# A change to a kernel

A Trainium2 kernel in raw Bass. Each change is traced through the code before it is run; then its result is given, and at the end why.

## The inputs

The reference program's inputs, by name, type and shape:

~~~text
L0_attn_hidden_states: float32 [8, 512, 128]
L0_attn_norm_w: float32 [128]
L0_attn_in_proj_w: float32 [128, 5152]
L0_attn_conv_w: float32 [3072, 4]
L0_attn_conv_b: float32 [3072]
L0_attn_dt_bias: float32 [32]
L0_attn_A_log: float32 [32]
L0_attn_D: float32 [32]
L0_attn_gate_norm_w: float32 [2048]
L0_attn_out_proj_w: float32 [2048, 128]
L0_ffn_ln1_g: float32 [128]
L0_ffn_ln1_b: float32 [128]
L0_ffn_w1: float32 [512, 128]
L0_ffn_b1: float32 [512]
L0_ffn_ln2_g: float32 [512]
L0_ffn_ln2_b: float32 [512]
L0_ffn_w2: float32 [128, 512]
L0_ffn_b2: float32 [128]
~~~

## The kernel

This version passes the check below. Parts that the changes do not touch are left out, as marked.

~~~python
from contextlib import ExitStack
import concourse.bass as bass
from concourse import mybir
F32 = mybir.dt.float32
F32R = mybir.dt.float32r
BF16 = mybir.dt.bfloat16
ALU = mybir.AluOpType
ACT = mybir.ActivationFunctionType
AX_X = mybir.AxisListType.X
P = 128
NB, S, DM = 8, 512, 128
H, HP, G, NS, KW = 32, 64, 8, 64, 4
DI = H * HP
CH = S // P
NCH = NB * CH
UNITS, R = G // 2, 4
SLOTS = UNITS * R
TILES = 10
CONVS = 6
HID = 512
HT = HID // P
EPS = 1e-5
MAGIC = 1.5 * 2.0 ** 23
Z0, X0, B0, C0, DT0 = 0, DI, 2 * DI, 2 * DI + G * NS, 2 * DI + 2 * G * NS
DPROJ = DT0 + H
PLAN = [[2, 3], [0, 1], [4], [5]]
CONV_ORDER = [(q, t) for q in range(UNITS) for r in range(R) for t in PLAN[r]]
NCONV = len(CONV_ORDER)
def tap_numbers():
    found, n = {}, 0
    for q in range(UNITS):
        for r in range(R):
            for shift in range(1, KW):
                for t in PLAN[r]:
                    found[q, t, shift] = n
                    n += 1
    return found
TAP = tap_numbers()
NTAP = len(TAP)
LAG_SSD, LAG_M, LAG_STATE, LAG_Y, LAG_SUM, LAG_VAR, LAG_FACTOR, LAG_NORM, LAG_OUT = 4, 5, 6, 7, 8, 12, 13, 14, 15
QUANT_SLOT = 7
XN_SLOT = 8
XO_SLOT = LAG_OUT
def back(b, n, lag):
    m = n - lag
    while m < 0:
        b, m = b - 1, m + SLOTS
    if isinstance(b, int) and not 0 <= b < NB:
        return None
    return b, m
def following(b):
    return None if isinstance(b, int) and b + 1 >= NB else b + 1
# ... lines 53 to 70 left out
MISC = misc_plan()
PROJ = [(4 * q + r, t) for q in range(UNITS) for r in range(R) for t in PLAN[r] + ["z"]]
assert len(PROJ) % 2 == 0
def proj_position(n, t):
    return PROJ.index((n, t))
assert len(MISC) % 2 == 0
def build(nc, hid_in, norm_w, in_w, conv_w, conv_b, dt_bias, a_log, d_skip, gnorm_w, out_w,
          ln1_g, ln1_b, w1, b1, ln2_g, ln2_b, w2, b2, out):
    ctx = ExitStack()
    with ctx:
        def sb(name, shape, dt=F32):
            return ctx.enter_context(nc.sbuf_tensor(name, shape, dt))
        def pb(name, shape, dt=F32):
            return ctx.enter_context(nc.psum_tensor(name, shape, dt))
        def sem(name):
            return ctx.enter_context(nc.semaphore(name))
# ... lines 87 to 117 left out
        xn_dram = nc.dram_tensor("xn_scratch", (P, NCH, DM), F32, kind="Internal").ap()
        res_dram = nc.dram_tensor("residual_scratch", (P, NCH, DM), F32, kind="Internal").ap()
        x1_dram = nc.dram_tensor("x1_scratch", (P, NCH, DM), F32, kind="Internal").ap()
# ... lines 121 to 124 left out
        conv = sb("conv", [P, 4, S])
# ... lines 126 to 128 left out
        cbs = sb("cbs", [P, 2, S])
# ... lines 130 to 136 left out
        gated = sb("gated", [P, 2, R, S])
# ... lines 138 to 144 left out
        def xn_of(ring, b):
            return ring[:, bass.ds(b % 2, 1), :].rearrange("p a s -> p (a s)")
        def chan_of(q, t):
            return 0 if t == 0 else 1 + (CONVS - 1) * (q % 2) + t - 1
        bank = [pb(f"bank{i}", [P, S]) for i in range(8)]
# ... lines 150 to 154 left out
        gflat = gated[:, :, :, :].rearrange("p a b s -> p (a b s)")
# ... lines 156 to 202 left out
        x1_stored = sem("x1_stored")
# ... lines 204 to 236 left out
        out_copied = sem("out_copied")
        xo_ready = sem("xo_ready")
        x1_done = sem("x1_done")
        pr_scan = sem("pr_scan")
        dt_aux = sem("dt_aux")
        out_step = sem("out_step")
        f_loaded = [sem("f_loaded_even"), sem("f_loaded_odd")]
        f_xstats = sem("f_xstats")
        f_xaggr = sem("f_xaggr")
        f_xeps = sem("f_xeps")
        f_xr = sem("f_xr")
        f_xn = sem("f_xn")
        f_xb = sem("f_xb")
        f_t = sem("f_t")
        f_tcopy = sem("f_tcopy")
        f_mm1 = sem("f_mm1")
        f_h = sem("f_h")
        f_gelu = sem("f_gelu")
        f_hstats = sem("f_hstats")
        f_haggr = sem("f_haggr")
        f_heps = sem("f_heps")
        f_hr = sem("f_hr")
        f_nrm = sem("f_nrm")
        f_nt = sem("f_nt")
        f_ntcopy = sem("f_ntcopy")
        f_mm2 = sem("f_mm2")
        f_out = sem("f_out")
        f_stored = [sem("f_stored_even"), sem("f_stored_odd")]
        b_load = sem("b_load")
        q_load = sem("q_load")
        q_ones = sem("q_ones")
        q_abs = sem("q_abs")
        q_tot = sem("q_tot")
        q_step = sem("q_step")
        q_t = sem("q_t")
        q_copied = sem("q_copied")
        def after(eng, s, per, b, i):
            if isinstance(b, int) and b * per + i + 1 <= 0:
                return
            eng.wait_ge(s, b * per + (i + 1))
        def raw_t(i):
            return work[:, 1024 * i:1024 * i + 1024].rearrange("p (c d) -> p c d", d=DM)
        qw, qt = conv[:, 0:2, :], conv[:, 2:4, :]
        ones = xn_stage[:, 0, :]
        qs = xn_stage[:, 1, :]
        fx = gated[:, 0, 0:2, :].rearrange("p a (c d) -> p a c d", d=DM)
        fxb = gated[:, 0, 2:4, :].rearrange("p a (c d) -> p a c d", d=DM)
        fo = gated[:, 1, 0:2, :].rearrange("p a (c d) -> p a c d", d=DM)
        fxn = xdt[:, 0, :].rearrange("p (c d) -> p c d", d=DM)
        fxt = xdt[:, 1, :]
        bias1 = xdt[:, 2, :]
        bias2 = xdt[:, 3, 0:DM]
        fh = gate[:, :, :]
        fge = lm[:, :, :, :].rearrange("p (k a) b s -> p k (a b) s", k=2)
        fnt = cdec[:, :, :]
        fst = sq[:, :]
        bn_x = fst[:, 0:6 * CH].rearrange("p (c k) -> p c k", k=6)
        mv_x = fst[:, 32:32 + 2 * CH].rearrange("p (c k) -> p c k", k=2)
        ve_x, r_x = fst[:, 48:48 + CH], fst[:, 64:64 + CH]
        bn_h = fst[:, 128:128 + 6 * CH].rearrange("p (c k) -> p c k", k=6)
        mv_h = fst[:, 160:160 + 2 * CH].rearrange("p (c k) -> p c k", k=2)
        ve_h, r_h = fst[:, 176:176 + CH], fst[:, 192:192 + CH]
        h_bank = (bank[1], bank[2], bank[6], bank[7])
        def ffn_steps(step, loop):
            for i in range(-1, 2):
                step(i, i % 2, i // 2)
            with loop(1, NB // 2 - 1) as k:
                step(k * 2, 0, k)
                step(k * 2 + 1, 1, k)
            for i in range(NB - 2, NB + 2):
                step(i, i % 2, i // 2)
        def there(i, shift):
            return not isinstance(i, int) or 0 <= i + shift < NB
        def reach(eng, s, value, per, more=0):
            if isinstance(value, int) and value * per + more <= 0:
                return
            eng.wait_ge(s, value * per + more)
        def tile_sources(q):
            found = []
            bsrc = raw_w2[:, P * q:P * q + P]
            csrc = raw_w2[:, G * NS + P * q:G * NS + P * q + P]
            found.append((0, (bsrc, lambda w: w[:, q, 0, :])))
            found.append((1, (csrc, lambda w: w[:, q, 1, :])))
            for t0, at in ((2, X0), (CONVS, Z0)):
                src = raw_w[:, at + 512 * q:at + 512 * q + 512].rearrange("p (a r d) -> p r a d", a=2, r=R)
                found.append((t0, (src, lambda w, t0=t0: w[:, q, t0:t0 + R, :].rearrange("p r (a d) -> p r a d", a=2))))
            return found
        NSMALL = 3 + 2 * UNITS * 4 + 4 + 4
        def misc_position(kind, n, k=0):
            return [j for j, x in enumerate(MISC) if x[0] == n and x[1] == kind][k]
        def misc_of(kind, n, k=0):
            return misc_bank[misc_position(kind, n, k) % 2][:, :]
        block = ctx.enter_context(nc.Block())
        @block.sync
        def _(sp):
# ... lines 332 to 336 left out
            with nc.allow_non_contiguous_dma(reason="small parameters"):
                sp.dma_start(nw[:, :], norm_w.rearrange("(p o) -> p o", o=1)).then_inc(small_loaded, 16)
                sp.dma_start(dtb[:, :], dt_bias.rearrange("(o h) -> o h", o=1).broadcast_to([P, H])).then_inc(small_loaded, 16)
                sp.dma_start(alog[:, :], a_log.rearrange("(o h) -> o h", o=1).broadcast_to([P, H])).then_inc(small_loaded, 16)
                for a in range(2):
                    half = slice(HP * a, HP * a + HP)
                    for q in range(UNITS):
# ... lines 344 to 349 left out
                        sp.dma_start(dskip[half, R * q:R * q + R],
                                     d_skip.rearrange("(q a r) -> q a r", q=UNITS, a=2)[q, a:a + 1].broadcast_to([HP, R])).then_inc(small_loaded, 16)
                for t, at in ((0, DI), (1, DI + G * NS)):
                    sp.dma_start(cw[:, :, t, :], conv_w[at:at + G * NS].rearrange("(q p) k -> p q k", p=P)).then_inc(small_loaded, 16)
# ... lines 354 to 360 left out
                for q in range(UNITS):
                    sp.dma_start(w_out[HP * a:HP * a + HP, R * q:R * q + R, :], src[:, q]).then_inc(wo_loaded, 16)
            for i in range(4):
                sp.wait_ge(resid, i + 1)
                sp.dma_start(res_dram[:, 8 * i:8 * i + 8, :], xg[i]).then_inc(res_stored, 16)
                sp.wait_ge(xn_done, i + 1)
                sp.dma_start(xn_dram[:, 8 * i:8 * i + 8, :], xc[i]).then_inc(xn_stored, 16)
            sp.wait_ge(res_stored, 64)
            sp.wait_ge(xn_stored, 64)
            def batch(b):
                if following(b) is not None:
                    sp.wait_ge(xnt_ready, b + 1)
                    sp.dma_start(xn_stage[:, :, :], xn_dram[:, bass.ds((b + 1) * CH, CH), :]).then_inc(staged, 16)
                if not (isinstance(b, int) and b == 0):
                    sp.wait_ge(x1_done, b)
                    sp.dma_start(x1_dram[:, bass.ds((b - 1) * CH, CH), :], r_stage[:, :, :]).then_inc(x1_stored, 16)
                    sp.wait_ge(x1_stored, b * 16)
                if not (isinstance(b, int) and b == NB):
                    sp.dma_start(r_stage[:, :, :], res_dram[:, bass.ds(b * CH, CH), :]).then_inc(res_loaded, 16)
            batch(0)
            with sp.Fori(1, NB - 1) as b:
                batch(b)
            batch(NB - 1)
            sp.wait_ge(silu_done, NB * NCONV)
            sp.dma_start(qw[:, 0, :].rearrange("p (t d) -> p t d", d=DM), w1.rearrange("(t p) d -> p t d", p=P)).then_inc(q_load, 16)
            sp.dma_start(qw[:, 1, :], w2).then_inc(q_load, 16)
            batch(NB)
            sp.dma_start(bias1[:, :], b1.rearrange("(o h) -> o h", o=1).broadcast_to([P, HID])).then_inc(b_load, 16)
            sp.dma_start(bias2[:, :], b2.rearrange("(o h) -> o h", o=1).broadcast_to([P, DM])).then_inc(b_load, 16)
            out_v = out.rearrange("b (c p) d -> b p c d", p=P)
            def store(j, par):
                sp.wait_ge(f_out, j + 1)
                sp.dma_start(out_v[bass.ds(j, 1)].rearrange("b p c d -> p (b c) d"), fo[:, par, :, :]).then_inc(f_stored[par], 16)
            def step(i, par, k):
                if there(i, 1):
                    reach(sp, f_xn, i, CH)
                    reach(sp, f_xb, i, 1)
                    sp.dma_start(fx[:, 1 - par, :, :], x1_dram[:, bass.ds((i + 1) * CH, CH), :]).then_inc(f_loaded[1 - par], 16)
                if there(i, -2):
                    store(i - 2, par)
            ffn_steps(step, sp.Fori)
            for par in range(2):
                sp.wait_ge(f_stored[par], 16 * (NB // 2))
        @block.gpsimd
        def _(gp):
            gp.memset(ident4[:, :], 0.0).then_inc(consts, 1)
            gp.memset(ident_b[:, :], 0.0).then_inc(consts, 1)
            gp.memset(sel[:, :, :], 0.0).then_inc(consts, 1)
            gp.memset(neghalf[:, :], -0.5).then_inc(consts, 1)
            gp.memset(inv_dm[:, :], 1.0 / DM).then_inc(consts, 1)
            gp.memset(eps_c[:, :], EPS).then_inc(consts, 1)
            gp.memset(one_c[:, :], 1.0).then_inc(consts, 1)
            gp.memset(zeros, 0.0).then_inc(consts, 1)
            gp.memset(blockones[:, :], 0.0).then_inc(consts, 1)
            gp.memset(hbd[:, :, :, :], 0.0).then_inc(consts, 1)
            gp.wait_ge(consts, 10)
            gp.affine_select(out=ident_b[:, :], in_=ident_b[:, :], compare_op=ALU.not_equal, fill=1.0, base=0,
                             pattern=[[-1, P]], channel_multiplier=1).then_inc(consts, 1)
            i4 = ident4[:, :].rearrange("p (c i) -> p c i", c=CH)
            gp.affine_select(out=i4, in_=i4, compare_op=ALU.not_equal, fill=1.0, base=0,
                             pattern=[[0, CH], [-1, P]], channel_multiplier=1).then_inc(consts, 1)
            for k in range(3):
                gp.wait_ge(consts, 12 + UNITS * k)
                part = sel[32 * k:32 * k + 32, :, :]
                part = part.rearrange("k (q r) (a c) -> k q r a c", r=R, a=2)
                for q in range(UNITS):
                    gp.affine_select(out=part[:, q], in_=part[:, q], compare_op=ALU.not_equal, fill=1.0, base=-8 * q,
                                     pattern=[[-1, R], [-4, 2], [0, P]], channel_multiplier=1).then_inc(consts, 1)
            for a in range(2):
                gp.wait_ge(consts, 12 + 3 * UNITS + a)
                gp.memset(blockones[HP * a:HP * a + HP, a:a + 1], 1.0).then_inc(consts, 1)
            gp.wait_ge(consts, 26)
            def rsqrt_chain(s, n0, vsum, r1, r2, rr, width):
                inv, eps, exponent = inv_dm[:, 0:width], eps_c[:, 0:width], neghalf[:, 0:width]
                gp.tensor_tensor(r2, vsum, inv, ALU.mult).then_inc(s, 1)
                gp.wait_ge(s, n0 + 1)
                gp.tensor_tensor(r1, r2, eps, ALU.add).then_inc(s, 1)
                gp.wait_ge(s, n0 + 2)
                gp.tensor_tensor(r1, r1, exponent, ALU.pow).then_inc(s, 1)
# ... lines 440 to 443 left out
                gp.wait_ge(s, n0 + 5)
                gp.tensor_tensor(r2, r2, eps, ALU.add).then_inc(s, 1)
                gp.wait_ge(s, n0 + 6)
                gp.tensor_tensor(r2, r2, exponent, ALU.pow).then_inc(s, 1)
# ... lines 448 to 454 left out
            for i in range(4):
                gp.wait_ge(t_done, i + 1)
                gp.tensor_tensor(xg[i], xg[i], raw_t(i), ALU.add).then_inc(resid, 1)
            gp.wait_ge(pr_split, 5)
            gp.wait_ge(xnlo, NB)
            def slot(b, n):
                q, r = divmod(n, R)
                if back(b, n, LAG_NORM) is not None:
                    bb, m = back(b, n, LAG_NORM)
                    v = m // R
                    after(gp, rbc_copied, UNITS, bb, v)
                    after(gp, sq_done, SLOTS, bb, m)
                    gp.tensor_tensor(gated[:, v % 2, m % R, :], gated[:, v % 2, m % R, :], rbs[:, :], ALU.mult).then_inc(normed, 1)
                ssd = back(b, n, LAG_M)
                if ssd is not None:
                    bb, m = ssd
                    mq, mr = divmod(m, R)
                    after(gp, xdt_done, SLOTS, bb, m)
                    after(gp, scanned, 2 * SLOTS, bb, 2 * m + 1)
                    after(gp, s_ready, SLOTS, bb, m - 2)
                    for a in range(2):
                        ldec = (lm[:, mr, a, :].rearrange("p (c i) -> p c i", c=CH)[:, 0:CH - 1, P - 1:P]
                                .broadcast_to([P, CH - 1, HP]))
                        gp.tensor_tensor(xw[:, mr % 2, :, HP * a:HP * a + HP],
                                         xdt[:, mr, :].rearrange("p (c d) -> p c d", c=CH)[:, 0:CH - 1, HP * a:HP * a + HP],
                                         ldec, ALU.mult).then_inc(xw_done, 1)
                    after(gp, cb_copied, 2 * UNITS, bb, 2 * mq + 1)
                    after(gp, xw_done, 2 * SLOTS, bb, 2 * m + 1)
                    gp.tensor_tensor(lm[:, mr, :, :], lm[:, mr, :, :], cbs[:, :, :], ALU.mult).then_inc(m_done, 1)
                yy = back(b, n, LAG_SUM)
                if yy is not None and yy[1] % R > 0:
                    bb, m = yy
                    after(gp, sq_done, SLOTS, bb, m)
                    after(gp, ssum_step, 3 * UNITS, bb, 3 * (m // R) + m % R - 2)
                    gp.tensor_tensor(ssum[:, m // R % 2, :], ssum[:, m // R % 2, :], sq[:, :], ALU.add).then_inc(ssum_step, 1)
                if r == 0 and back(b, n, LAG_VAR) is not None:
                    bb, m = back(b, n, LAG_VAR)
                    v = m // R
                    after(gp, var_copied, UNITS, bb, v)
                    after(gp, rexp_done, UNITS, bb, v - 1)
                    gp.tensor_tensor(rtok[:, :], vtok[:, :], neghalf[:, 0:2 * CH], ALU.pow).then_inc(rstd_done, 1)
            for n in range(SLOTS):
                slot(0, n)
            with gp.Fori(1, NB - 1) as b:
                for n in range(SLOTS):
                    slot(b, n)
            for b in (NB - 1, NB):
                for n in range(SLOTS):
                    slot(b, n)
            gp.wait_ge(xo_ready, NB)
            gp.wait_ge(b_load, 32)
            def step(i, par, k):
                if there(i, 1):
                    reach(gp, f_xaggr, i, CH, 2 * CH)
                    gp.tensor_tensor(ve_x, mv_x[:, :, 1], eps_c[:, 0:CH], ALU.add).then_inc(f_xeps, 1)
                    reach(gp, f_xeps, i, 1, 2)
                    reach(gp, f_xn, i, CH, CH)
                    gp.tensor_tensor(r_x, ve_x, neghalf[:, 0:CH], ALU.pow).then_inc(f_xr, 1)
                if there(i, -1):
                    reach(gp, f_haggr, i, CH)
                    gp.tensor_tensor(ve_h, mv_h[:, :, 1], eps_c[:, 0:CH], ALU.add).then_inc(f_heps, 1)
                    reach(gp, f_heps, i, 1)
                    reach(gp, f_nrm, i, CH, -CH)
                    gp.tensor_tensor(r_h, ve_h, neghalf[:, 0:CH], ALU.pow).then_inc(f_hr, 1)
                if there(i, 0):
                    reach(gp, f_loaded[par], k, 16, 16)
                    reach(gp, f_out, i, 1, -1)
                    gp.tensor_tensor(fxb[:, par, :, :], fx[:, par, :, :],
                                     bias2[:, :].unsqueeze(1).broadcast_to([P, CH, DM]), ALU.add).then_inc(f_xb, 1)
            ffn_steps(step, gp.Fori)
        @block.scalar
        def _(act):
            for i in range(4):
                act.wait_ge(cent, i + 1)
                act.activation(raw_t(i), xc[i], ACT.Square).then_inc(sqd, 1)
            act.wait_ge(w_norm, 1)
            act.activation(wdt_hi[:, :], raw_w2[:, DT0 - 4096:DT0 - 4096 + H], ACT.Copy).then_inc(w_split_dt, 1)
            act.wait_ge(w_norm, 2)
            for q in range(UNITS):
                for t0, src in tile_sources(q):
                    act.activation(src[1](w_hi), src[0], ACT.Copy).then_inc(whi, 1)
            for b in range(NB):
                act.wait_ge(xn_t, b + 1)
                if b >= 2:
                    act.wait_ge(dt_mm, b - 1)
                act.activation(xn_hi[:, b % 2, :], bank[b % 2][:, :], ACT.Copy).then_inc(xnhi, 1)
            act.wait_ge(dtstep_v, 2)
            act.activation(aexp[:, :, :], aexp[:, :, :], ACT.Exp).then_inc(dtstep_a, 1)
            act.wait_ge(dtstep_v, 4)
            act.activation(wk[1], wk[1], ACT.Exp, scale=-1.0).then_inc(dtstep_a, 1)
            act.wait_ge(dtstep_v, 20)
            act.activation(wk[4], wk[4], ACT.Exp, scale=-1.0).then_inc(dtstep_a, 1)
            for i in range(NB):
                act.wait_ge(da_t, i + 1)
                act.activation(da_parts[:, S * i:S * i + S], bank[i % 2][0:96, 0:S // 2].bitcast(BF16), ACT.Copy).then_inc(da_copied, 1)
            act.wait_ge(wo_loaded, 16 * 2 * UNITS)
            act.wait_ge(small_loaded, NSMALL * 16)
# ... lines 552 to 555 left out
            act.wait_ge(xnt_ready, 1)
            act.activation(xn_hi[:, 0, :], bank[6][:, :], ACT.Copy).then_inc(hi_done, 1)
            def slot(b, n):
                q, r = divmod(n, R)
                real = not (isinstance(b, int) and b == NB)
                if real:
                    for t in PLAN[r]:
                        ci = CONV_ORDER.index((q, t))
                        after(act, proj_ready, NCONV, b, ci)
                        after(act, silu_done, NCONV, b, ci - 4)
                        act.activation(conv[:, ci % 4, :], proj_bank[proj_position(n, t) % 2][:, :], ACT.Identity,
                                       scale=cw[:, q, t, KW - 1:KW], bias=cb_bias[:, q, t:t + 1]).then_inc(acc_init, 1)
                prev = back(b, n, 1)
                if prev is not None:
                    bb, m = prev
                    pq, prr = divmod(m, R)
                    for t in PLAN[prr]:
                        i = CONV_ORDER.index((pq, t))
                        after(act, tap, NTAP, bb, TAP[pq, t, KW - 1])
                        if t == 0:
                            after(act, bt_ready, UNITS, bb, pq - 1)
                            after(act, cb_ready, 2 * UNITS, bb, 2 * (pq - 1) + 1)
                        elif t == 1:
                            after(act, cdec_done, SLOTS, bb, 4 * (pq - 2) + 3)
                        else:
                            after(act, skipped, SLOTS, bb, 4 * (pq - 2) + t - 2)
                        act.activation(chan[:, chan_of(pq, t), :], conv[:, i % 4, :], ACT.Silu).then_inc(silu_done, 1)
                st = back(b, n, LAG_STATE + 1)
                if st is not None:
# ... lines 585 to 591 left out
                if yy is not None:
# ... lines 593 to 599 left out
                    else:
                        after(act, ssum_step, 3 * UNITS, bb, 3 * v + m % R - 2)
                        dst = sq[:, :]
                    act.activation(dst, gated[:, v % 2, m % R, :], ACT.Square).then_inc(sq_done, 1)
                if r == 1 and back(b, n, LAG_FACTOR) is not None:
                    bb, m = back(b, n, LAG_FACTOR)
                    v = m // R
                    after(act, rstd_done, UNITS, bb, v)
                    after(act, rbc_ready, UNITS, bb, v - 1)
                    act.activation(rexp[:, :, :], rtok[:, :].unsqueeze(2).broadcast_to([P, 2 * CH, HP]), ACT.Copy).then_inc(rexp_done, 1)
                ssd = back(b, n, LAG_SSD)
                if n == XN_SLOT and following(b) is not None:
# ... lines 612 to 625 left out
                if r == 1 and back(b, n, LAG_M) is not None:
# ... lines 627 to 631 left out
                    for a in range(2):
                        after(act, cb_ready, 2 * UNITS, bb, 2 * v + a)
                        after(act, m_done, SLOTS, bb, m - 1)
                        act.activation(cbs[:, a, :], misc_of("cb", n, a), ACT.Copy).then_inc(cb_copied, 1)
                if ssd is not None:
                    bb, m = ssd
# ... lines 638 to 658 left out
            for k in range(2):
                act.wait_ge(q_t, k + 1)
                act.activation((w1t, w2t)[k][:, :], bank[k][:, :], ACT.Copy).then_inc(q_copied, 1)
            def step(i, par, k):
                if there(i, 0):
                    for c in range(CH):
                        reach(act, f_h, i, CH, c + 1)
                        reach(act, f_nt, i, HT, -HT)
                        act.activation(fge[:, par, c, :], fh[:, c, :], ACT.Gelu).then_inc(f_gelu, 1)
                if there(i, 1):
                    reach(act, f_t, i, 1, 2)
                    reach(act, f_mm1, i, CH, CH)
                    act.activation(fxt, bank[0][:, :], ACT.Identity, scale=fg1[:, :], bias=fb1[:, :]).then_inc(f_tcopy, 1)
                if there(i, -1):
                    for t in range(HT):
                        reach(act, f_nt, i, HT, t + 1 - HT)
                        reach(act, f_mm2, i, 1, -1)
                        act.activation(fnt[:, t, :], bank[3 + t % 2][:, :], ACT.Identity, scale=fg2[:, t:t + 1],
                                       bias=fb2[:, t:t + 1]).then_inc(f_ntcopy, 1)
# ... lines 678 to 680 left out
        def _(dve):
            V = nc.vector
            dve.wait_ge(x_loaded, 64)
            for i in range(4):
                V.tensor_reduce(stat[:, 8 * i:8 * i + 8], xg[i], AX_X, ALU.add).then_inc(mean_sum, 1)
            dve.wait_ge(mean_sum, 4)
            V.tensor_scalar(stat[:, 32:64], stat[:, 0:32], 1.0 / DM, None, ALU.mult).then_inc(mean_sum, 1)
            dve.wait_ge(mean_sum, 5)
            for i in range(4):
# ... lines 690 to 692 left out
            for i in range(4):
                dve.wait_ge(sqd, i + 1)
                V.tensor_reduce(stat[:, 64 + 8 * i:72 + 8 * i], raw_t(i), AX_X, ALU.add).then_inc(sq_sum, 1)
            dve.wait_ge(w_loaded, 32)
            dve.wait_ge(small_loaded, NSMALL * 16)
# ... lines 698 to 721 left out
            def chain(ins):
                nonlocal step
                step += 1
                ins.then_inc(dtstep_v, 1)
                dve.wait_ge(dtstep_v, step)
# ... lines 727 to 735 left out
            for k in range(2):
                V.tensor_tensor(raw3[:, 16 * k:16 * k + 16, :], bank[2 + k][:, :].rearrange("p (c h) -> p c h", h=H),
                                dtb[:, :].unsqueeze(1).broadcast_to([P, 16, H]), ALU.add).then_inc(dt_raw, 1)
            dve.wait_ge(dt_raw, 2)
            chain(V.tensor_scalar(wk[1], wk[0], -1.0, None, ALU.mult))
# ... lines 741 to 755 left out
            w4 = wk[4].rearrange("p (c h) -> p c h", h=H)
            V.tensor_tensor(w4, dt_all[:, :, :], aexp[:, 0:1, :].broadcast_to([P, NCH, H]), ALU.mult).then_inc(dt_aux, 1)
            dve.wait_ge(dt_aux, 2)
            V.tensor_scalar(wk[4], wk[4], 200.0, None, ALU.min).then_inc(dt_aux, 1)
# ... lines 760 to 769 left out
            for i in range(NB):
                dve.wait_ge(pr_t, i + 1)
                for c in range(CH):
                    at = S * i + P * c
                    V.tensor_tensor_scan(prod[:, at:at + P], bank[2 + i % 2][0:H, P * c:P * c + P], zeros[:, :], 1.0,
                                         ALU.mult, ALU.add).then_inc(pr_scan, 1)
            dve.wait_ge(pr_scan, NCH)
            res = work[0:H, 0:4096]
            V.tensor_copy(pr_parts[0:H, :], prod).then_inc(pr_split, 1)
# ... lines 779 to 788 left out
            dve.wait_ge(hi_done, 1)
            V.tensor_tensor(xn_lo[:, 0, :], bank[6][:, :], xn_hi[:, 0, :].bitcast(F32), ALU.subtract).then_inc(lo_done, 1)
            def slot(b, n):
                q, r = divmod(n, R)
                real = not (isinstance(b, int) and b == NB)
                ssd = back(b, n, LAG_SSD)
                if ssd is not None:
# ... lines 796 to 798 left out
                    for a in range(2):
                        after(dve, bc_ready, 3 * SLOTS, bb, 3 * m + a)
                        V.tensor_tensor_scan(lm[:, mr, a, :], bc_bank[(3 * m + a) % 2][:, :], ident4[:, :], 0.0,
                                             ALU.mult, ALU.add).then_inc(scanned, 1)
                if ssd is not None:
                    bb, m = ssd
# ... lines 805 to 811 left out
                if real:
                    for shift in range(1, KW):
                        for t in PLAN[r]:
# ... lines 815 to 819 left out
                            V.scalar_tensor_tensor(out=conv[:, ci % 4, shift:S], in0=proj_bank[i % 2][:, 0:S - shift],
                                                   scalar=cw[:, q, t, KW - 1 - shift:KW - shift],
                                                   in1=conv[:, ci % 4, shift:S], op0=ALU.mult, op1=ALU.add).then_inc(tap, 1)
                st = back(b, n, LAG_STATE)
                if st is not None:
# ... lines 825 to 830 left out
                    for c in range(1, CH - 1):
                        after(dve, hstep, 3 * SLOTS, bb, 3 * m + c - 1)
                        V.scalar_tensor_tensor(out=hpk[:, m % 2, c, :], in0=hpk[:, m % 2, c - 1, :],
                                               scalar=pend[:, m % R, c:c + 1], in1=sbank[:, NS * c:NS * c + NS],
                                               op0=ALU.mult, op1=ALU.add).then_inc(hstep, 1)
                if ssd is not None:
                    bb, m = ssd
                    mr = m % R
                    after(dve, bc_ready, 3 * SLOTS, bb, 3 * m + 2)
                    pbank = bc_bank[(3 * m + 2) % 2]
                    V.tensor_copy(pend[:, mr, :].unsqueeze(2),
                                  pbank[:, :].rearrange("p (c i) -> p c i", c=CH)[:, :, P - 1:P]).then_inc(pend_done, 1)
                    V.tensor_tensor(cdec[:, mr, :], pbank[:, :], chan[:, chan_of(mq, 1), :], ALU.mult).then_inc(cdec_done, 1)
                yy = back(b, n, LAG_Y)
                if yy is not None:
# ... lines 846 to 848 left out
                    after(dve, out_step, SLOTS, bb, m - 8)
                    V.scalar_tensor_tensor(out=gated[:, v % 2, mr, :], in0=chan[:, chan_of(v, 2 + mr), :],
                                           scalar=dskip[:, m:m + 1], in1=y_bank[:, :],
                                           op0=ALU.mult, op1=ALU.add).then_inc(skipped, 1)
                    after(dve, gate_done, SLOTS, bb, m)
                    after(dve, skipped, SLOTS, bb, m)
                    V.tensor_tensor(gated[:, v % 2, mr, :], gated[:, v % 2, mr, :], gate[:, mr, :],
                                    ALU.mult).then_inc(gated_done, 1)
                if n == XN_SLOT and following(b) is not None:
                    after(dve, hi_done, 1, b, 1)
                    V.tensor_tensor(xn_of(xn_lo, following(b)), misc_of("xn", n), xn_of(xn_hi, following(b)).bitcast(F32),
                                    ALU.subtract).then_inc(lo_done, 1)
                if n == XO_SLOT and back(b, n, SLOTS) is not None:
                    bb, _ = back(b, n, SLOTS)
                    after(dve, xo_ready, 1, bb, 0)
                    dve.wait_ge(res_loaded, bb * 16 + 16)
                    xs = r_stage[:, :, :]
                    V.tensor_tensor(xs, misc_of("xo", n).rearrange("p (c d) -> p c d", d=DM), xs, ALU.add).then_inc(x1_done, 1)
            for n in range(SLOTS):
                slot(0, n)
# ... lines 869 to 871 left out
            def quantise():
                qn = 0
                def qchain(ins):
                    nonlocal qn
                    qn += 1
                    ins.then_inc(q_step, 1)
                    dve.wait_ge(q_step, qn)
                V.memset(ones, 1.0).then_inc(q_ones, 1)
                dve.wait_ge(q_tot, 1)
                mean, scale, inv = qs[:, 4:6], qs[:, 8:10], qs[:, 12:14]
                qchain(V.tensor_scalar(mean, bank[0][:, 0:2], 1.0 / (HID * DM), EPS, ALU.mult, ALU.max))
                qchain(V.reciprocal(scale, mean))
                qchain(V.reciprocal(inv, scale))
                for k in range(2):
                    w, t = qw[:, k, :], qt[:, k, :]
                    qchain(V.tensor_scalar(t, w, scale[:, k:k + 1], 2.0, ALU.mult, ALU.min))
                    qchain(V.tensor_scalar(t, t, -2.0, MAGIC, ALU.max, ALU.add))
                    qchain(V.tensor_scalar(t, t, MAGIC, None, ALU.subtract))
                    qchain(V.tensor_scalar(t, t, 1.0, -1.0, ALU.min, ALU.max))
                    qchain(V.scalar_tensor_tensor(out=t, in0=t, scalar=inv[:, k:k + 1], in1=w, op0=ALU.mult, op1=ALU.subtract))
                    qchain(V.tensor_tensor(w, w, t, ALU.add))
            for b in (NB - 1, NB):
                for n in range(SLOTS):
                    slot(b, n)
                    if (b, n) == (NB, QUANT_SLOT):
                        quantise()
            dve.wait_ge(xo_ready, NB)
            def step(i, par, k):
                def last_aggr(mv, bn, s):
                    V.bn_aggr(mv[:, CH - 1, :], bn[:, CH - 1, :]).then_inc(s, 1)
                if there(i, 1):
                    for c in range(CH):
                        if c == 0:
                            reach(dve, f_loaded[1 - par], k + par, 16, 16)
                            reach(dve, f_xn, i, CH, CH)
                        else:
                            reach(dve, f_xstats, i, CH, CH + c)
                        V.bn_stats(bn_x[:, c, :], fx[:, 1 - par, c, :]).then_inc(f_xstats, 1)
                        if c > 0:
                            V.bn_aggr(mv_x[:, c - 1, :], bn_x[:, c - 1, :]).then_inc(f_xaggr, 1)
                    reach(dve, f_xstats, i, CH, 2 * CH)
                    if not there(i, 0):
                        last_aggr(mv_x, bn_x, f_xaggr)
                if there(i, 0):
                    for c in range(CH):
                        reach(dve, f_mm1, i, CH, c + 1)
                        reach(dve, f_gelu, i, CH, c + 1 - CH)
                        V.tensor_tensor(fh[:, c, :], h_bank[c][:, :], bias1[:, :], ALU.add).then_inc(f_h, 1)
                        if c == 0 and there(i, 1):
                            last_aggr(mv_x, bn_x, f_xaggr)
                if there(i, -1):
                    for c in range(CH):
                        reach(dve, f_gelu, i, CH, c + 1 - CH)
                        reach(dve, f_hstats, i, CH, c - CH)
                        if c == 0:
                            reach(dve, f_nrm, i, CH, -CH)
                        V.bn_stats(bn_h[:, c, :], fge[:, 1 - par, c, :]).then_inc(f_hstats, 1)
                        if c > 0:
                            V.bn_aggr(mv_h[:, c - 1, :], bn_h[:, c - 1, :]).then_inc(f_haggr, 1)
                    reach(dve, f_hstats, i, CH)
                if there(i, -2):
                    reach(dve, f_mm2, i, 1, -1)
                    reach(dve, f_xb, i, 1, -1)
                    reach(dve, f_stored[par], k - 2, 16, 16)
                    V.tensor_tensor(fo[:, par, :, :], bank[5][:, :].rearrange("p (c d) -> p c d", d=DM),
                                    fxb[:, par, :, :], ALU.add).then_inc(f_out, 1)
                if there(i, -1):
                    last_aggr(mv_h, bn_h, f_haggr)
                if there(i, 1):
                    reach(dve, f_xr, i, 1, 2)
                    reach(dve, f_t, i, 1, 1)
                    for c in range(CH):
                        V.tensor_scalar(fxn[:, c, :], fx[:, 1 - par, c, :], mv_x[:, c, 0:1], r_x[:, c:c + 1],
                                        ALU.subtract, ALU.mult).then_inc(f_xn, 1)
                if there(i, -1):
                    reach(dve, f_hr, i, 1)
                    for c in range(CH):
                        V.tensor_scalar(fge[:, 1 - par, c, :], fge[:, 1 - par, c, :], mv_h[:, c, 0:1], r_h[:, c:c + 1],
                                        ALU.subtract, ALU.mult).then_inc(f_nrm, 1)
            dve.wait_ge(b_load, 32)
            ffn_steps(step, dve.Fori)
        @block.tensor
        def _(pe):
            MM, TR = nc.tensor.matmul, nc.tensor.transpose
            pe.wait_ge(consts, 26)
            pe.wait_ge(w_split_dt, 2)
            def dt_products(b):
                pe.wait_ge(xnlo, b + 1)
                for c in range(CH):
                    dst = bank[2 + b // 4][:, H * (CH * (b % 4) + c):H * (CH * (b % 4) + c + 1)]
                    tok = slice(P * c, P * c + P)
                    MM(dst, xn_hi[:, b % 2, tok], wdt_hi[:, :], start=True, stop=False)
                    MM(dst, xn_lo[:, b % 2, tok], wdt_hi[:, :], start=False, stop=False)
                    last = MM(dst, xn_hi[:, b % 2, tok], wdt_lo[:, :], start=False, stop=True)
                last.then_inc(dt_mm, 1)
            for b in range(NB):
                pe.wait_ge(xn_done, b // 2 + 1)
                if b >= 2:
                    pe.wait_ge(xnlo, b - 1)
                for c in range(CH):
                    last = TR(bank[b % 2][:, P * c:P * c + P], xc[b // 2][:, CH * (b % 2) + c, :], ident)
                last.then_inc(xn_t, 1)
                if b >= 1:
                    dt_products(b - 1)
            dt_products(NB - 1)
            pe.wait_ge(dtstep_a, 3)
            pe.wait_ge(dt_raw, 2)
            for i in range(NB):
                if i >= 2:
                    pe.wait_ge(pr_scan, CH * (i - 1))
                for c in range(CH):
                    at = (CH * i + c) * H
                    last = TR(bank[2 + i % 2][0:H, P * c:P * c + P], wk[4][:, at:at + H], ident)
                last.then_inc(pr_t, 1)
            pe.wait_ge(da_split_done, 1)
            for i in range(NB):
                if i >= 2:
                    pe.wait_ge(da_copied, i - 1)
                for c in range(CH):
                    at = (CH * i + c) * 3 * H
                    last = TR(bank[i % 2][0:96, 0:S // 2].bitcast(BF16)[:, P * c:P * c + P], da_split[:, at:at + 3 * H], ident_b[:, :])
                last.then_inc(da_t, 1)
            pe.wait_ge(da_copied, NB + 1)
# ... lines 995 to 997 left out
            def misc_free(b, n, kind, k=0):
                at = misc_position(kind, n, k)
                bb = b
                while True:
                    at -= 2
                    if at < 0:
                        at, bb = at + len(MISC), bb - 1
                        if isinstance(bb, int) and bb < 0:
                            return
                    pn, pkind, lag, pk = MISC[at]
# ... lines 1008 to 1014 left out
                if pkind == "cb":
                    after(pe, cb_copied, 2 * UNITS, wb, 2 * (wm // R) + pk)
                elif pkind == "bt":
                    after(pe, bt_copied, UNITS, wb, wm // R)
                elif pkind == "xt":
                    after(pe, xdt_done, SLOTS, wb, wm)
                elif pkind == "s":
                    after(pe, hstep, 3 * SLOTS, wb, 3 * wm + 2)
                elif pkind == "var":
                    after(pe, var_copied, UNITS, wb, wm // R)
                elif pkind == "rbc":
                    after(pe, rbc_copied, UNITS, wb, wm // R)
                elif pkind == "xo":
                    after(pe, x1_done, 1, wb, 0)
            def proj_free(b, i):
                bb = b
                while True:
                    i -= 2
                    if i < 0:
                        i, bb = i + len(PROJ), bb - 1
                        if isinstance(bb, int) and bb < 0:
                            return
                    pn, pt = PROJ[i]
# ... lines 1038 to 1044 left out
            def transpose_xn(src, dst):
                for c in range(CH):
                    last = TR(dst[:, P * c:P * c + P], src[:, c, :], ident)
                last.then_inc(xnt_ready, 1)
# ... lines 1049 to 1063 left out
            def spread(bb, m, k):
                i = 3 * m + k
                pm, pk = divmod(i - 2, 3)
                if pk < 2:
                    after(pe, scanned, 2 * SLOTS, bb, 2 * pm + pk)
                else:
                    after(pe, cdec_done, SLOTS, bb, pm)
                first = (0, P, HP)[k]
                MM(bc_bank[i % 2][:, :], sel[:, m, first:first + P], (pr_parts if k == 2 else da_parts)[:, bass.ds(bb * S, S)],
                   start=True, stop=True).then_inc(bc_ready, 1)
# ... lines 1074 to 1182 left out
            for b in (NB - 1, NB):
                for n in range(SLOTS):
                    slot(b, n)
                    if (b, n) == (NB, QUANT_SLOT):
                        pe.wait_ge(q_abs, 2)
                        pe.wait_ge(q_ones, 1)
                        MM(bank[0][:, 0:2], ones, qs[:, 0:2], start=True, stop=True).then_inc(q_tot, 1)
            for k in range(2):
                pe.wait_ge(q_step, 9 + 6 * k)
# ... lines 1192 to 1194 left out
            pe.wait_ge(q_copied, 2)
            def step(i, par, k):
                if there(i, -2):
                    reach(pe, f_ntcopy, i, HT, -HT)
                    reach(pe, f_out, i, 1, -2)
                    for c in range(CH):
                        for t in range(HT):
                            last = MM(bank[5][:, P * c:P * c + P], fnt[:, t, P * c:P * c + P], w2t[:, P * t:P * t + P],
                                      start=(t == 0), stop=(t == HT - 1))
                    last.then_inc(f_mm2, 1)
                if there(i, 1):
                    reach(pe, f_xn, i, CH, 2 * CH)
                    reach(pe, f_tcopy, i, 1, 1)
                    for c in range(CH):
                        last = TR(bank[0][:, P * c:P * c + P], fxn[:, c, :], ident)
                    last.then_inc(f_t, 1)
                    reach(pe, f_tcopy, i, 1, 2)
                    for c in range(CH):
                        reach(pe, f_h, i, CH, c + 1)
                        MM(h_bank[c][:, :], fxt[:, P * c:P * c + P], w1t[:, :], start=True, stop=True).then_inc(f_mm1, 1)
                if there(i, -1):
                    for t in range(HT):
                        reach(pe, f_nrm, i, CH)
                        reach(pe, f_ntcopy, i, HT, t - 1 - HT)
                        for c in range(CH):
                            last = TR(bank[3 + t % 2][:, P * c:P * c + P], fge[:, 1 - par, c, P * t:P * t + P], ident)
                        last.then_inc(f_nt, 1)
            ffn_steps(step, pe.Fori)
_INS = ["L0_attn_hidden_states", "L0_attn_norm_w", "L0_attn_in_proj_w", "L0_attn_conv_w", "L0_attn_conv_b",
# ... lines 1224 to 1226 left out
def kernel(**inputs):
# ... lines 1228 to 1232 left out
    for name in _INS:
        a = _np.ascontiguousarray(inputs[name])
        arrays[f"in_{name}"] = a
        args.append(nc.dram_tensor(f"in_{name}", a.shape, mybir.dt.from_np(a.dtype), kind="ExternalInput").ap())
    out = nc.dram_tensor("out_tokens", (NB, S, DM), F32, kind="ExternalOutput").ap()
# ... lines 1238 to 1241 left out
~~~

## The check

Each version is built for the chip and then run in the instruction-level simulator with its race detector on. The run must end, and the outputs must be finite and agree with the reference within bounds. A version can fail by a data race, a semaphore race, a deadlock, NaN or inf, wrong values, a read of memory that it has not written, or a refusal by the build. The simulator fills memory that was never written with NaN and refuses most reads of bytes that still belong to an earlier tile.

## Change 1, to the kernel above

~~~diff
--- before.py
+++ after.py
@@ -261,7 +261,7 @@
         f_ntcopy = sem("f_ntcopy")
         f_mm2 = sem("f_mm2")
         f_out = sem("f_out")
-        f_stored = [sem("f_stored_even"), sem("f_stored_odd")]
+        f_stored = sem("f_stored")
         b_load = sem("b_load")
         q_load = sem("q_load")
         q_ones = sem("q_ones")
@@ -279,9 +279,8 @@
         qw, qt = conv[:, 0:2, :], conv[:, 2:4, :]
         ones = xn_stage[:, 0, :]
         qs = xn_stage[:, 1, :]
-        fx = gated[:, 0, 0:2, :].rearrange("p a (c d) -> p a c d", d=DM)
-        fxb = gated[:, 0, 2:4, :].rearrange("p a (c d) -> p a c d", d=DM)
-        fo = gated[:, 1, 0:2, :].rearrange("p a (c d) -> p a c d", d=DM)
+        fx = cbs[:, :, :].rearrange("p a (c d) -> p a c d", d=DM)
+        fres = gflat.rearrange("p (c d) -> p c d", d=DM)
         fxn = xdt[:, 0, :].rearrange("p (c d) -> p c d", d=DM)
         fxt = xdt[:, 1, :]
         bias1 = xdt[:, 2, :]
@@ -385,22 +384,23 @@
             sp.dma_start(qw[:, 0, :].rearrange("p (t d) -> p t d", d=DM), w1.rearrange("(t p) d -> p t d", p=P)).then_inc(q_load, 16)
             sp.dma_start(qw[:, 1, :], w2).then_inc(q_load, 16)
             batch(NB)
-            sp.dma_start(bias1[:, :], b1.rearrange("(o h) -> o h", o=1).broadcast_to([P, HID])).then_inc(b_load, 16)
-            sp.dma_start(bias2[:, :], b2.rearrange("(o h) -> o h", o=1).broadcast_to([P, DM])).then_inc(b_load, 16)
             out_v = out.rearrange("b (c p) d -> b p c d", p=P)
-            def store(j, par):
+            def store(j):
                 sp.wait_ge(f_out, j + 1)
-                sp.dma_start(out_v[bass.ds(j, 1)].rearrange("b p c d -> p (b c) d"), fo[:, par, :, :]).then_inc(f_stored[par], 16)
+                sp.dma_start(out_v[bass.ds(j, 1)].rearrange("b p c d -> p (b c) d"), fres[:, bass.ds(j * CH, CH), :]).then_inc(f_stored, 16)
             def step(i, par, k):
                 if there(i, 1):
                     reach(sp, f_xn, i, CH)
-                    reach(sp, f_xb, i, 1)
                     sp.dma_start(fx[:, 1 - par, :, :], x1_dram[:, bass.ds((i + 1) * CH, CH), :]).then_inc(f_loaded[1 - par], 16)
+                if isinstance(i, int) and i == -1:
+                    sp.dma_start(bias1[:, :], b1.rearrange("(o h) -> o h", o=1).broadcast_to([P, HID])).then_inc(b_load, 16)
+                if isinstance(i, int) and i == 0:
+                    sp.dma_start(bias2[:, :], b2.rearrange("(o h) -> o h", o=1).broadcast_to([P, DM])).then_inc(b_load, 16)
+                    sp.dma_start(fres, x1_dram).then_inc(b_load, 16)
                 if there(i, -2):
-                    store(i - 2, par)
+                    store(i - 2)
             ffn_steps(step, sp.Fori)
-            for par in range(2):
-                sp.wait_ge(f_stored[par], 16 * (NB // 2))
+            sp.wait_ge(f_stored, 16 * NB)
         @block.gpsimd
         def _(gp):
             gp.memset(ident4[:, :], 0.0).then_inc(consts, 1)
@@ -502,7 +502,6 @@
                 for n in range(SLOTS):
                     slot(b, n)
             gp.wait_ge(xo_ready, NB)
-            gp.wait_ge(b_load, 32)
             def step(i, par, k):
                 if there(i, 1):
                     reach(gp, f_xaggr, i, CH, 2 * CH)
@@ -516,11 +515,9 @@
                     reach(gp, f_heps, i, 1)
                     reach(gp, f_nrm, i, CH, -CH)
                     gp.tensor_tensor(r_h, ve_h, neghalf[:, 0:CH], ALU.pow).then_inc(f_hr, 1)
-                if there(i, 0):
-                    reach(gp, f_loaded[par], k, 16, 16)
-                    reach(gp, f_out, i, 1, -1)
-                    gp.tensor_tensor(fxb[:, par, :, :], fx[:, par, :, :],
-                                     bias2[:, :].unsqueeze(1).broadcast_to([P, CH, DM]), ALU.add).then_inc(f_xb, 1)
+                if isinstance(i, int) and i == 0:
+                    gp.wait_ge(b_load, 48)
+                    gp.tensor_tensor(fres, fres, bias2[:, :].unsqueeze(1).broadcast_to([P, NCH, DM]), ALU.add).then_inc(f_xb, 1)
             ffn_steps(step, gp.Fori)
         @block.scalar
         def _(act):
@@ -916,6 +913,8 @@
                     for c in range(CH):
                         reach(dve, f_mm1, i, CH, c + 1)
                         reach(dve, f_gelu, i, CH, c + 1 - CH)
+                        if isinstance(i, int) and i == 0:
+                            dve.wait_ge(b_load, 16)
                         V.tensor_tensor(fh[:, c, :], h_bank[c][:, :], bias1[:, :], ALU.add).then_inc(f_h, 1)
                         if c == 0 and there(i, 1):
                             last_aggr(mv_x, bn_x, f_xaggr)
@@ -929,26 +928,26 @@
                         if c > 0:
                             V.bn_aggr(mv_h[:, c - 1, :], bn_h[:, c - 1, :]).then_inc(f_haggr, 1)
                     reach(dve, f_hstats, i, CH)
-                if there(i, -2):
-                    reach(dve, f_mm2, i, 1, -1)
-                    reach(dve, f_xb, i, 1, -1)
-                    reach(dve, f_stored[par], k - 2, 16, 16)
-                    V.tensor_tensor(fo[:, par, :, :], bank[5][:, :].rearrange("p (c d) -> p c d", d=DM),
-                                    fxb[:, par, :, :], ALU.add).then_inc(f_out, 1)
-                if there(i, -1):
-                    last_aggr(mv_h, bn_h, f_haggr)
                 if there(i, 1):
                     reach(dve, f_xr, i, 1, 2)
                     reach(dve, f_t, i, 1, 1)
                     for c in range(CH):
                         V.tensor_scalar(fxn[:, c, :], fx[:, 1 - par, c, :], mv_x[:, c, 0:1], r_x[:, c:c + 1],
                                         ALU.subtract, ALU.mult).then_inc(f_xn, 1)
+                        if c == 0 and there(i, -1):
+                            last_aggr(mv_h, bn_h, f_haggr)
+                elif there(i, -1):
+                    last_aggr(mv_h, bn_h, f_haggr)
+                if there(i, -2):
+                    reach(dve, f_mm2, i, 1, -1)
+                    dve.wait_ge(f_xb, 1)
+                    place = fres[:, bass.ds((i - 2) * CH, CH), :]
+                    V.tensor_tensor(place, bank[5][:, :].rearrange("p (c d) -> p c d", d=DM), place, ALU.add).then_inc(f_out, 1)
                 if there(i, -1):
                     reach(dve, f_hr, i, 1)
                     for c in range(CH):
                         V.tensor_scalar(fge[:, 1 - par, c, :], fge[:, 1 - par, c, :], mv_h[:, c, 0:1], r_h[:, c:c + 1],
                                         ALU.subtract, ALU.mult).then_inc(f_nrm, 1)
-            dve.wait_ge(b_load, 32)
             ffn_steps(step, dve.Fori)
         @block.tensor
         def _(pe):
~~~

### Trace

1. The hunks in the diff's order.
 - `f_stored` changes from an even/odd pair to one semaphore.
 - `fx` moves from `gated[:, 0, 0:2, :]` to `cbs`. `fxb` and `fo` go. `fres` views all of `gated` through `gflat`.
 - SP: the two bias loads move into `step`, `bias1` at i == -1 and `bias2` at i == 0. A load of `fres` from `x1_dram` joins them at i == 0. All three use `b_load`. The wait on `f_xb` before the `fx` load goes, and stores read `fres`. The final wait becomes `16 * NB`.
 - GpSimd: the early `wait_ge(b_load, 32)` goes. The per-step `fxb` add becomes one add over `fres` at i == 0 behind `wait_ge(b_load, 48)`.
 - DVE: `wait_ge(b_load, 16)` is added before the `fh` add at i == 0. The output add moves after `fxn`, the last `mv_h` aggregate moves after the first `fxn` block, and the early `wait_ge(b_load, 32)` goes.

2. Single `f_stored`: does any wait see a partial mixture of stores? The old intermediate reader, `reach(dve, f_stored[par], k - 2, 16, 16)`, is removed with `fo`. The only remaining wait is `sp.wait_ge(f_stored, 16 * NB)` = 128, the sum of all eight stores, which only their joint completion can reach.

3. Shapes. `cbs` is [P, 2, 512], so `fx` is [P, 2, 4, 128], as before. `gated` is 2·4·512 = 4096 floats per partition, and `fres` is 32·128 = 4096 floats, [P, 32, 128]. `x1_dram` is (P, 32, 128), so the whole-tensor DMA matches. `bass.ds(j * CH, CH)` runs from 0:4 for j = 0 to 28:32 for j = 7, inside the tensor. No new storage is allocated.

4. Is `cbs` free when SP first loads `fx`? At i = -1, `reach(sp, f_xn, -1, CH)` forms -4 and emits no wait. Before that, `batch(NB)` waits for `x1_done` at 8 and `x1_stored` at 128. The last GpSimd reader of `cbs` is the `lm` product for m = 15 of batch 7, at n = 4 of batch 8, and it increments `m_done`. The eighth `x1_done` comes from DVE at `XO_SLOT` = 15 of batch 8, after `xo_ready`. By the dataflow the output product needs y of that tile, which needs the multiplied `lm`; the PE waits between them are in left-out lines. On the printed evidence the reuse looks ordered.

5. Is all of `gated` free when `fres` is loaded? Its last users are the `normed` multiply and the output product that feeds `xo_ready`. The same `x1_done` wait stands before the load. The new part, `gated[:, 1, 2:4, :]`, has the same pipeline users as the part already reused. The DRAM source is complete because `sp.wait_ge(x1_stored, b * 16)` at b = 8 waits for the last x1 store.

6. Does dropping `f_xb` on SP let an `fx` half be overwritten early? The GpSimd reader of `fx` is gone, leaving DVE. At step i the half of block i-1 is refilled. Block i-1 was normalised at step i-2, when `f_xn` reached 4i. SP waits for 4i: at i = 1 it waits 4 before refilling half 0, and at i = 6 it waits 24. That count closes the question, and the statistics reads precede the normalisation through `f_xaggr` and `f_xr`.

7. `fres` users. GpSimd waits for 48, the sum of all three `b_load` DMAs, before its SBUF-only add, so `bias2` and every block have landed. DVE waits for `f_xb` at 1, whose only printed increment is that add. The output add has one PSUM input, `bank[5]`, and one SBUF input, which is legal for VectorE. SP stores block j after `f_out` ≥ j + 1, while later DVE writes go to other blocks.

8. Can the reordered DVE steps deadlock? At i = 1, GpSimd first needs `f_xaggr` 12 and `f_xn` 8, then gives `f_xr` 3. DVE needs `f_xr` 3 and `f_t` 2, normalises, and issues `last_aggr(mv_h, ...)` after the first block, giving `f_haggr` 4. GpSimd can then give `f_hr` 1.
 At i = 2, PE issues its second-layer product before its wait on `f_xn`, and needs only `f_out` ≥ 0, which emits nothing. DVE's wait `f_mm2` ≥ 1 can be met.
 At i = 8, `there(8, 1)` is false and the `elif` issues the last aggregate. At i = 9 only the output branch runs. No cycle appears.

9. `bias1` on DVE: which increments can meet `dve.wait_ge(b_load, 16)`? The SP lines, with i put in, issue in this order:
 - i = -1: `fx` half 0, then `bias1` with `b_load` +16.
 - i = 0: `reach(sp, f_xn, 0, CH)` forms 0·4 + 0 = 0 and returns without a wait. The `fx` half 1 load follows, then `bias2` with `b_load` +16, then `fres` with `b_load` +16.
 `there(0, -2)` is false, so no store wait stands between these either. SP can have all three DMAs in flight together.

10. Does queue order make the first 16 belong to `bias1`? The Trainium skill's page "DMA: Bandwidth & Descriptors" says that completion is not FIFO per issuing engine and that each participating SDMA engine posts its own +1. It warns that two DMAs in flight on one semaphore can fill an intermediate count before the earlier one has landed. For example, 12 increments of `bias1` and 4 of `bias2` or `fres` make 16 while part of `bias1` is missing. On HWDGE, a DMA using k < 16 engines also has 16 - k written at once.

11. Does another wait on DVE order `bias1` before `fh`? Before the add at c = 0, DVE waits for `f_mm1` ≥ 1, which traces back through `fxt`, `f_t`, `fxn` and `f_loaded[0]`. That last semaphore covers `fx` half 0, a different DMA issued before `bias1`. DVE's own step 0 also waits on `f_loaded[1]`, again another DMA. None is a completion of `bias1`.
 The removed `dve.wait_ge(b_load, 32)` was safe because only two DMAs incremented `b_load` and 32 was their full total. The new 16 is an intermediate value out of 48. The suspicion therefore stands: different increments can meet this wait, and the read of `bias1` is unordered with its load.

12. Ranking. The addressing, reuse, WAR counts and progress checked above close as far as the printed lines go. The `b_load` wait at 16 does not. Its ambiguity is in the instruction structure, not in a rare timing: three DMAs share the semaphore with no wait between their issues. The consequence for `bias1` would be a data race or a stale value, but the semaphore condition is met first, at the wait itself. The forecast is a semaphore race on `b_load`. The remaining chance of a pass lies in a detector that does not examine intermediate DMA counts.

Verdict before the run: it fails with a semaphore race (chance of passing: 10 in 100).

### Result

The version passed the check.

## Why change 1 passed

A near version failed with a data race:

~~~text
RaceCondition: Single-core race (core 0)
WRITE(conv) without proper synchronization with prior op READ(conv) which is PE instruction #5058, but this WRITE is only synchronized with PE instructions through #5057. The current op is SDMA packets on HWDGE queue of SP (qSPDynamicHW) engines 0,1,2,3,4,5,6,7,8,9,10,11,12,13,14,15 (#90 on engine 0).
Prior Instruction I-9068 :  PE Matmult wait:S[q_step]>=9 out=[dt.float32@bank0_set:[[512, 128], [1, 128]]] in=[dt.float32@ident4_set:[[512, 128], [1, 128]], dt.float32@conv_set:[[2048, 128], [1, 128]]] start_tensor_calc=True stop_tensor_calc=True is_transpose=True tile_size=(128, 128) tile_position=(0, 0) 
[cut]
~~~

From that version to this one:

~~~diff
--- before.py
+++ after.py
@@ -280,5 +280,5 @@
         ones = xn_stage[:, 0, :]
         qs = xn_stage[:, 1, :]
-        fx = conv[:, 0:2, :].rearrange("p a (c d) -> p a c d", d=DM)
+        fx = cbs[:, :, :].rearrange("p a (c d) -> p a c d", d=DM)
         fres = gflat.rearrange("p (c d) -> p c d", d=DM)
         fxn = xdt[:, 0, :].rearrange("p (c d) -> p c d", d=DM)
~~~

The likeliest place to break was the reuse of a buffer for `fx`. SP fills half 0 at i = -1, where `reach(sp, f_xn, i, CH)` forms -4 and emits no wait. The last wait on compute work before that load is in `batch(NB)`: `sp.wait_ge(x1_done, b)`.

`fx = cbs[:, :, :]` fits this protection. The last `cbs` reader is GpSimd's `lm` product, in slot 4 of batch 8. The eighth `x1_done` comes in slot 15 of that batch, after `xo_ready`, and the output it adds depends on that product (the PE links are not printed).

In the near version `fx` was `conv[:, 0:2, :]`, the bytes of `qw`. PE transposes `qw` after its last slot, behind `pe.wait_ge(q_step, 9 + 6 * k)`. The message names such a transpose, waiting for `q_step` >= 9, as PE #5058, while the SP write is synchronized only through #5057. The write is likely the first `fx` load. `x1_done` proves nothing about work PE issues after the transposes that signal `xo_ready`. The rule comes from the message: a write must be ordered after earlier reads of its bytes.

The `b_load` wait at 16 drew no error. The Trainium skill still calls such an intermediate count ambiguous with several DMAs in flight. Here another wait covers the data: before the `fh` add, DVE's step 0 waits for `f_loaded[1]` at 16, and the `fx` half 1 load was issued after `bias1` on the same queue. By the skill page an increment lands only after every earlier write from its SDMA engine, and both loads have 128 outer entries, so k = 16. The full 16 then implies that `bias1` has landed. This was not run on a chip.

The trace in hindsight. Step 12 turned an ambiguous count into a likely checker failure. It called it "a semaphore race on `b_load`", assuming without a check that the detector treats `dve.wait_ge(b_load, 16)` as ambiguous between DMAs. The run did not report it. An increment that the wait did not count can race when it is ordered neither after the wait nor after the counted increments; no message shows how the detector judged the later loads' increments here.

The printed issue order, `bias1` before `bias2` and `fres` on one queue, was not by itself a sign that the wait is safe, since nothing is ordered across the DMA engines of a queue. The count of 16 alone remains ambiguous by the skill page, so the premise of step 10 stands. Step 11 is false where it calls the read of `bias1` unordered with its load: it named the wait on `f_loaded[1]` but dismissed it as another DMA. The data race or stale value of step 12 falls with it. Step 10's remark about k < 16 has no bearing: these transfers have 128 outer entries on both sides, which by the skill page's rule gives k = 16.

Step 4 found the wait that protects `cbs`, and hedged only on the unprinted PE links. It did not compare `cbs` with `conv`, whose late `qw` transposes are not ordered before `x1_done`. The counts in steps 6 to 8 recount correctly, but step 8 is wrong that PE's product at i = 2 needs only `f_out`: `reach(pe, f_ntcopy, i, HT, -HT)` also waits for `f_ntcopy` at 4, which ACT gives in its step 1, so no cycle arises.

To carry over. When a buffer is reused for a later phase's loads, find its last reader on every engine and check that the loading queue's last wait comes after that reader; a DMA read earlier in the same ring needs no wait. For an intermediate DMA count on a shared semaphore whose uncounted increments are ordered neither after the wait nor after the counted ones, look for an earlier wait that already shows the counted DMA landed, as the wait on `f_loaded[1]` does here for `bias1`; without one, report it as a hazard.
